# A change to a kernel

A Trainium2 kernel in raw Bass. Each change is traced through the code before it is run; then its result is given, and at the end why.

## The inputs

From the reference program:

~~~python
kernel_name = 'mk_adaln_d1_jaxref_r4_297c4b'
~~~

The reference program's inputs, by name, type and shape:

~~~text
L0_attn_hidden_states: float32 [2, 2048, 256]
L0_attn_ln_gamma: float32 [256]
L0_attn_ln_beta: float32 [256]
L0_attn_W_qkv: float32 [768, 256]
L0_attn_b_qkv: float32 [768]
L0_attn_W_out: float32 [256, 256]
L0_attn_b_out: float32 [256]
L0_ffn_gate_w: float32 [8, 256]
L0_ffn_gate_b: float32 [8]
L0_ffn_w1: float32 [8, 256, 256]
L0_ffn_b1: float32 [8, 256]
L0_ffn_w2: float32 [8, 256, 256]
L0_ffn_b2: float32 [8, 256]
L0_ffn_w3: float32 [8, 256, 256]
L0_ffn_b3: float32 [8, 256]
L0_c: float32 [2, 256]
L0_wmod: float32 [256, 1536]
~~~

## The kernel

This version passes the check below. Parts that the changes do not touch are left out, as marked.

~~~python
import concourse.bass as bass
from concourse import mybir
from contextlib import ExitStack
P = 128
B, S, H = 2, 2048, 256
HEADS, HD = 16, 16
EXPERTS = 8
EPS = 1e-5
FLOOR = 0.25
KC = H // P
CHUNK = 512
CHUNKS = S // CHUNK
TILES = CHUNK // P
STILES = S // P
HEADROWS = B * HEADS
# ... lines 16 to 20 left out
C_COND, C_BQK, C_LNG, C_LNB = 0, 4, 8, 10
# ... lines 22 to 24 left out
R_BV, R_BO, R_GB = 0, H, 2 * H
NROWS = 2 * H + EXPERTS
SA, CA, GA, SB_, CB, GB = range(6)
M_CA, M_SA, M_GA, M_GB = range(4)
def build(nc, x, cols, rows, wmod, wqkv_t, wout_t, gate_t, w1, w2, w3, b3, ident, ident_b, out):
    f32, f32r, bf16, u32 = mybir.dt.float32, mybir.dt.float32r, mybir.dt.bfloat16, mybir.dt.uint32
    ALU, ACT, AX = mybir.AluOpType, mybir.ActivationFunctionType, mybir.AxisListType
    ds = bass.ds
# ... lines 33 to 35 left out
    def sem(name):
        return ctx.enter_context(nc.semaphore(name))
    with ctx:
        q_parts = nc.dram_tensor("q_parts", [PARTS, HEADROWS * HD, S], bf16, kind="Internal").ap()
        k_parts = nc.dram_tensor("k_parts", [PARTS, HEADROWS * HD, S], bf16, kind="Internal").ap()
        xs = sb("xs", [P, B, STILES, H])
        cs = sb("cs", [P, NCOLS])
        rs = sb("rs", [P, NROWS])
        mod = sb("mod", [P, B, 4, H])
        gah = sb("gah", [P, B, 2, H])
        mean1 = sb("mean1", [P, B, STILES])
        rstd1 = sb("rstd1", [P, B, STILES])
        modc = sb("modc", [P, 2, KC, B])
        wout = sb("wout", [P, KC, H])
        gatew = sb("gatew", [P, KC, EXPERTS])
        b3s = sb("b3s", [EXPERTS, H])
        idf = sb("idf", [P, P])
        idb = sb("idb", [P, P], bf16)
        cw = sb("cw", [P, B, STILES, EXPERTS])
        small = sb("small", [P, 384])
        raw = sb("raw", [P, 3, KC, H])
        exb = sb("exb", [P, 2, 2 * KC])
        t3 = sb("t3", [P, 4 * TILES * H])
        at = [0]
# ... lines 60 to 70 stand in the diff
        mneg = piece(4)
        mres = piece(4)
        mres2 = piece(4)
        sig = piece(4)
        free_at_first = piece(3)
        ctx_sum = [piece(TILES * (HD + 1)).rearrange("p (t n) -> p t n", t=TILES) for _ in range(2)]
        rec = [piece(4) for _ in range(B)]
        logits = sb("logits", [P, B, STILES, EXPERTS])
        mparts = [sb(f"mparts{n}", [P, PARTS, TILES], bf16) for n in range(2)]
        mrows = [sb(f"mrows{n}", [PARTS * TILES, P], bf16) for n in range(2)]
        b3g = sb("b3g", [EXPERTS, B, H])
        early = ExitStack()
        def sb_early(name, shape, dt=f32):
            return early.enter_context(nc.sbuf_tensor(name, shape, dt))
        vall = sb_early("vall", [P, HEADROWS * STILES * HD])
        pall = sb_early("pall", [P, STILES * CHUNK])
        q6 = sb_early("q6", [P, 2, S], bf16)
        k6 = sb_early("k6", [P, 2, S], bf16)
# ... lines 89 to 94 stand in the diff
            return late.enter_context(nc.sbuf_tensor(name, shape, dt))
        ht_h = sb_late("ht_h", [P, KC, B, S], f32r)
        ht_l = sb_late("ht_l", [P, KC, B, S], f32r)
        wx_h = sb_late("wx_h", [P, 2, 4, KC, H], f32r)
        wx_l = sb_late("wx_l", [P, 2, 4, KC, H], f32r)
        with nc.sbuf_tensor("call", [P, HEADROWS * STILES * HD], f32) as call:
            pass
        hid_h = sb_late("hid_h", [P, 2, B, KC, CHUNK], f32r)
        hid_l = sb_late("hid_l", [P, 2, B, KC, CHUNK], f32r)
# ... lines 104 to 108 left out
        h_tile = s1[:, 0].rearrange("p b (t f) -> p b t f", f=H)
        y_tile = s1[:, 1].rearrange("p b (t f) -> p b t f", f=H)
        xn_t = s1[:, 2].rearrange("p b (k s) -> p b k s", k=KC)
        wm = call[:, 4096:4096 + KC * 6 * H].rearrange("p (k n) -> p k n", k=KC)
        qk_f = pall[:, 0:4 * CHUNK].rearrange("p (o s) -> p o s", o=4)
        parts = pall[:, 4 * CHUNK:].bitcast(bf16).rearrange("p (b o r s) -> p b o r s", b=B, o=4, r=PARTS)
        rest = acc_sb
        prob = pall[:, :].rearrange("p (k s) -> p k s", s=CHUNK)
        t3v = t3[:, :].rearrange("p (u n) -> p u n", u=4)
        k6f = k6[:, :, :].bitcast(f32)
        wqkv = t3[:, 2 * TILES * H:2 * TILES * H + KC * 3 * H].rearrange("p (k n) -> p k n", k=KC)
        c_tile = [k6f[:, b].rearrange("p (t f) -> p t f", f=H) for b in range(B)]
        z_tile = [t3v[:, b].rearrange("p (t f) -> p t f", f=H) for b in range(B)]
        hc_t = ctx_t = [t3v[:, 2 + b].rearrange("p (k s) -> p k s", k=KC) for b in range(B)]
        cwt = [t3v[0:EXPERTS, 2 + n, 0:CHUNK] for n in range(2)]
        h_full = t3v[:, 0].rearrange("p (n s) -> p n s", n=2)
        cond_b = t3v[:, 0, 0:KC * B * P].rearrange("p (k b n) -> p k b n", k=KC, b=B)
        gtmp = t3v[:, 1, 0:2 * H].rearrange("p (a n) -> p a n", a=2)
# ... lines 127 to 133 stand in the diff
        BACK = [4, 2, 4] + [3] * 12 + [2]
        SCORE, ST = 0, 3
        acc_ps = ps[:, ACC, :]
        ctx_ps = ps[:, MISC, :].rearrange("p (t g n) -> p t g n", t=TILES, g=4)
        mt_ps = ps[0:PARTS * TILES, MISC, 0:P // 2].bitcast(bf16)
        cols_in = sem("cols_in")
        const_in = sem("const_in")
        x_in = [sem(f"x_in{n}") for n in range(2)]
# ... lines 142 to 147 left out
        dve_step = sem("dve_step")
        pool_step = sem("pool_step")
        var_ready = sem("var_ready")
        std_ready = sem("std_ready")
# ... lines 152 to 154 left out
        xr_done = sem("xr_done")
# ... lines 156 to 185 left out
        proj_mm = sem("proj_mm")
        proj_read = sem("proj_read")
        z_ready = sem("z_ready")
        ht_mm = sem("ht_mm")
        ht_ready = sem("ht_ready")
        gate_mm = sem("gate_mm")
        gl_read = sem("gl_read")
        logits_less = sem("logits_less")
        gate_exp = sem("gate_exp")
        cw_done = sem("cw_done")
        cwt_mm = sem("cwt_mm")
# ... lines 197 to 202 stand in the diff
        w_split = sem("w_split")
        h_mm = sem("h_mm")
        relu_out = sem("relu_out")
        low_out = sem("low_out")
        l3_mm = sem("l3_mm")
        l3_out = sem("l3_out")
        o_out = [sem(f"o_out{b}") for b in range(B)]
        CONSTS = 7 * 16
        STEPS = HEADROWS * CHUNKS
# ... lines 212 to 214 left out
        def wait_apart(eng, semaphore, value):
            eng.wait_ge(semaphore, value)
            eng.nop(nofuse=True)
        def on_two(ap, n):
            return ap.unsqueeze(1).to_broadcast([P, n, ap.shape[1]])
        block = ctx.enter_context(nc.Block())
        @block.sync
        def _(sp):
            sp.dma_start(cs[:, :], cols).then_inc(cols_in, 16)
            xv = x.rearrange("b (t p) f -> p b t f", p=P)
            for c in range(CHUNKS):
                for b in range(B):
                    t = ds(c * TILES, TILES)
                    sp.dma_start(xs[:, b, t, :], xv[:, b, t, :]).then_inc(x_in[c > 0], 16)
                if c == 0:
# ... lines 230 to 232 left out
                    sp.dma_start(wout[:, :, :], wout_t.rearrange("(k p) n -> p k n", p=P)).then_inc(const_in, 16)
# ... lines 234 to 237 left out
            with sp.Fori(0, CHUNKS) as c:
                for b in range(B):
                    sp.wait_ge(parts_ready, c * (4 * B) + 4 * (b + 1))
                    for o in range(4):
                        row = (b * KC + o % KC) * P
                        dst = (q_parts, k_parts)[o // KC][:, row:row + P, ds(c * CHUNK, CHUNK)]
                        sp.dma_start(dst.rearrange("r p s -> p r s"), parts[:, b, o]).then_inc(parts_out[b], 16)
            def load_head(g, s):
                for term, (qr, kr) in enumerate(((0, 0), (0, 1), (0, 2), (1, 0), (1, 1), (2, 0))):
                    for dst, src, r in ((q6, q_parts, qr), (k6, k_parts, kr)):
                        sp.dma_start(dst[term * HD:(term + 1) * HD, s, :],
                                     src[r, ds(g * HD, HD), :]).then_inc(head_in[s], 16)
            def load_m(n, par, s, c):
                sp.wait_ge(mt_copied, n + 1)
                for r in range(PARTS):
                    sp.dma_start(q6[TROWS + r:TROWS + r + 1, s, c * CHUNK:(c + 1) * CHUNK],
# ... lines 254 to 270 left out
            with sp.Fori(1, HEADROWS // 2 - 1) as i:
                steps(i, False, False)
            steps(HEADROWS // 2 - 1, False, True)
# ... lines 274 to 277 left out
            with sp.Fori(1, EXPERTS) as e:
# ... lines 279 to 281 left out
            for c in range(CHUNKS):
                for b in range(B):
                    sp.wait_ge(l3_out, 4 * (FLAT - CHUNKS + c + 1) + 2 * (b + 1))
                    t = ds(c * TILES, TILES)
                    sp.dma_start(ov[:, b, t, :], xs[:, b, t, :]).then_inc(o_out[b], 16)
# ... lines 287 to 289 left out
        def _(pe):
# ... lines 291 to 293 left out
            for b in range(B):
                for n in range(3):
                    for k in range(KC):
                        last = mm(ps[:, 3 * b + n, :], cond_b[:, k, b, :], wm[:, k, n * CHUNK:(n + 1) * CHUNK],
                                  start=(k == 0), stop=(k == KC - 1))
            for kind, blk in enumerate((SB_, CB)):
                for f in range(KC):
                    for k in range(KC):
                        col = (kind * KC + f) * B
                        last = mm(ps[:, 6, col:col + B], wm[:, k, blk * H + f * P:blk * H + (f + 1) * P],
# ... lines 304 to 307 left out
            def project(c, first):
                for b in range(B):
# ... lines 310 to 312 left out
                    for k in range(KC):
                        for t in range(TILES):
                            last = nc.tensor.transpose(ps[:, k, t * P:(t + 1) * P],
                                                       y_tile[:, b, t, k * P:(k + 1) * P], idf[:, :])
                    last.then_inc(xt_mm, 1)
                for b in range(B):
                    pe.wait_ge(xn_ready, c * (2 * B) + 2 * (b + 1))
                    for o in range(4):
                        if not (first and b == 0):
                            pe.wait_ge(part1_ready, c * (4 * B) + (4 * b + o - 3))
                        for k in range(KC):
                            last = mm(ps[:, 2 + o, :], wqkv[:, k, o * P:(o + 1) * P], xn_t[:, b, k, :],
                                      start=(k == 0), stop=(k == KC - 1))
                        last.then_inc(qk_mm, 1)
                    for u in range(2):
                        if not (first and b == 0):
                            pe.wait_ge(v_ready, c * (2 * B) + (2 * b + u - 1))
                        for t in (2 * u, 2 * u + 1):
                            for k in range(KC):
                                last = mm(ps[:, 6 + u, (t % 2) * H:(t % 2 + 1) * H],
                                          xn_t[:, b, k, t * P:(t + 1) * P], wqkv[:, k, 2 * H:3 * H],
# ... lines 334 to 336 left out
            with pe.Fori(1, CHUNKS) as c:
                project(c, False)
            def scores(n, s, c, u):
# ... lines 340 to 342 left out
                q0 = c * CHUNK + t * P
                mm(ps[:, SCORE + RING[u], :], q6[0:TROWS, s, q0:q0 + P],
                   k6[0:TROWS, s, kb * CHUNK:(kb + 1) * CHUNK], start=True, stop=True).then_inc(scores_mm, 1)
# ... lines 346 to 349 left out
            def pv(n, s, q):
# ... lines 351 to 353 left out
                for j in range(4):
                    k = 4 * q + j
                    last = mm(ps[32 * j:32 * (j + 1), ACC, :], vs[:, s, k, :], prob[:, k, :],
                              start=(q == 0), stop=(q == QUADS - 1))
                last.then_inc(pv_mm, 1)
            def ctx_out(n, par):
                pe.wait_ge(acc_out, n + 1)
                for t in range(TILES):
                    last = nc.tensor.transpose(ps[:, MISC, t * P:(t + 1) * P], acc_sb[:, par, t * P:(t + 1) * P],
                                               idf[:, :])
                last.then_inc(ctx_mm, 1)
            def steps(i, first, last):
                for s in range(2):
                    for c in range(CHUNKS):
# ... lines 368 to 376 left out
                        for q in range(QUADS):
                            for j in range(4):
# ... lines 379 to 381 left out
                                mm(ps[:, ST + RING[k], :], k6[0:TROWS + PARTS, s, k * P:(k + 1) * P],
                                   q6[0:TROWS + PARTS, s, c * CHUNK:(c + 1) * CHUNK],
# ... lines 384 to 411 left out
            with pe.Fori(1, HEADROWS // 2 - 1) as i:
                steps(i, False, False)
            steps(HEADROWS // 2 - 1, False, True)
# ... lines 415 to 417 left out
            def front(c, first):
                for b in range(B):
# ... lines 420 to 424 left out
                    for k in range(KC):
                        for t in range(TILES):
                            last = nc.tensor.transpose(ps[:, k, t * P:(t + 1) * P],
                                                       c_tile[b][:, t, k * P:(k + 1) * P], idf[:, :])
                    last.then_inc(ct_mm, 1)
                for b in range(B):
                    pe.wait_ge(ct_ready, c * (2 * B) + 2 * (b + 1))
                    if not first:
                        pe.wait_ge(proj_read, c * B + (b - 1))
# ... lines 434 to 440 stand in the diff
                for b in range(B):
                    pe.wait_ge(z_ready, c * B + (b + 1))
                    if not (first and b == 0):
                        pe.wait_ge(ht_ready, c * (2 * B) + 2 * b)
                    for k in range(KC):
                        for t in range(TILES):
                            last = nc.tensor.transpose(ps[:, 6 + k, t * P:(t + 1) * P],
                                                       z_tile[b][:, t, k * P:(k + 1) * P], idf[:, :])
                    last.then_inc(ht_mm, 1)
                for b in range(B):
                    pe.wait_ge(ht_ready, c * (2 * B) + 2 * (b + 1))
                    for t in range(TILES):
                        for k in range(KC):
                            last = mm(ps[:, b, t * EXPERTS:(t + 1) * EXPERTS],
# ... lines 455 to 460 stand in the diff
            with pe.Fori(1, CHUNKS - 1) as c:
# ... lines 462 to 482 stand in the diff
                for k in range(KC):
                    for a, m in ((0, 0), (1, 0), (0, 1)):
                        last = mm(o, stationary[a](k), moving[m](k), start=(n == 0), stop=(n == 3 * KC - 1))
                        n += 1
                return last
            pe.wait_ge(ht_low, B * KC * CHUNKS)
            with pe.Fori(0, EXPERTS // 2) as e2:
                for s in range(2):
                    wait_apart(pe, w_split, e2 * 2 + (s + 1))
                    with pe.Fori(0, CHUNKS) as c:
                        f = e2 * (2 * CHUNKS) + c + s * CHUNKS
                        for b in range(B):
                            for fo in range(KC):
                                pe.wait_ge(relu_out, f * 8 + (2 * b + fo + 1))
                                three(ps[:, 2 * b + fo, :],
                                      [lambda k, w=w: w[:, s, 0, k, fo * P:(fo + 1) * P] for w in (wx_h, wx_l)],
                                      [lambda k, h=h: h[:, k, b, ds(c * CHUNK, CHUNK)] for h in (ht_h, ht_l)]
                                      ).then_inc(h_mm, 1)
                        for b in range(B):
                            pe.wait_ge(low_out, f * 8 + (2 * b + 4))
                            for fo in range(KC):
                                three(ps[:, 2 * b + fo, :],
                                      [lambda k, w=w: w[:, s, 1, k, fo * P:(fo + 1) * P] for w in (wx_h, wx_l)],
                                      [lambda k, h=h: h[:, 0, b, k, :] for h in (hid_h, hid_l)]).then_inc(h_mm, 1)
                        for b in range(B):
                            pe.wait_ge(low_out, f * 8 + (4 + 2 * b + 4))
                            for u in range(2):
                                pe.wait_ge(l3_out, f * 4 + (2 * b + u + 1))
                                for t in (2 * u, 2 * u + 1):
                                    last = three(ps[:, 4 + 2 * b + u, (t % 2) * H:(t % 2 + 1) * H],
# ... lines 513 to 517 left out
        def _(act):
            act.wait_ge(cols_in, 16)
            nc.scalar.activation(sig, cs[:, C_COND:C_COND + 4], ACT.Exp, scale=-1.0).then_inc(sig_done, 1)
            act.wait_ge(const_in, CONSTS)
            def root(nth, b):
                act.wait_ge(var_ready, nth + 1)
                nc.scalar.activation(std[b], var[b], ACT.Sqrt).then_inc(std_ready, 1)
            def transposed(c, b):
                act.wait_ge(xt_mm, c * B + (b + 1))
                for k in range(KC):
                    nc.scalar.activation(xn_t[:, b, k, :], ps[:, k, :], ACT.Identity,
                                         scale=cs[:, C_LNG + k:C_LNG + k + 1],
                                         bias=cs[:, C_LNB + k:C_LNB + k + 1]).then_inc(xn_ready, 1)
            def projected(c, b, first):
                if not first:
                    act.wait_ge(parts_out[b], c * (16 * 4))
                for o in range(4):
# ... lines 535 to 537 left out
                    bias = cs[:, C_BQK + o:C_BQK + o + 1]
                    nc.scalar.activation(qk_f[:, o, :], ps[:, 2 + o, :], ACT.Identity, bias=bias)
                    nc.scalar.activation(parts[:, b, o, 0, :], ps[:, 2 + o, :], ACT.Identity,
                                         bias=bias).then_inc(part1_ready, 1)
            def pair(c, first, last):
                nth = c * (2 * B) + 2 * B
                transposed(c, 0)
                transposed(c, 1)
                for b in range(B):
                    if not last:
                        root(nth + b, b)
                for b in range(B):
                    projected(c, b, first)
                    if not last:
                        root(nth + (B + b), b)
# ... lines 553 to 555 left out
            with act.Fori(1, CHUNKS - 1) as c:
                pair(c, False, False)
            pair(CHUNKS - 1, False, True)
            def acc_copy(n, par):
                act.wait_ge(pv_mm, (n + 1) * QUADS)
                nc.scalar.activation(acc_sb[:, par, :], acc_ps, ACT.Copy).then_inc(acc_out, 1)
            def m_copy(n, par, fresh, in_place):
# ... lines 563 to 565 left out
                nc.scalar.activation(mrows[par][:, :], mt_ps, ACT.Copy).then_inc(mt_copied, 1)
            def steps(i, first, last):
                for s in range(2):
                    for c in range(CHUNKS):
                        n = i * (2 * CHUNKS) + (s * CHUNKS + c)
                        step0 = first and s == 0 and c == 0
                        for k in range(STILES):
# ... lines 573 to 575 left out
                            nc.scalar.activation(prob[:, k, :], ps[:, ST + RING[k], :], ACT.Exp,
                                                 scale=HD ** -0.5).then_inc(exp_done, 1)
# ... lines 578 to 589 left out
            with act.Fori(1, HEADROWS // 2 - 1) as i:
                steps(i, False, False)
            steps(HEADROWS // 2 - 1, False, True)
# ... lines 593 to 595 left out
            def front(c):
                for b in range(B):
                    if not (isinstance(c, int) and c == 0):
                        wait_apart(act, ct_mm, (c - 1) * B + (b + 1))
                    nc.scalar.activation(c_tile[b].rearrange("p t (h d) -> p h t d", d=HD),
                                         ctx_h[:, b, :, ds(c * TILES, TILES), :], ACT.Copy).then_inc(c_copied, 1)
                for b in range(B):
                    act.wait_ge(ct_mm, c * B + (b + 1))
                    if not (isinstance(c, int) and c < 2):
                        act.wait_ge(gate_mm, (c - 2) * B + (b + 1))
                        act.wait_ge(ht_low, (c - 2) * (B * KC) + KC * (b + 1))
# ... lines 607 to 623 stand in the diff
            with act.Fori(1, CHUNKS - 1) as c:
                front(c + 1)
                back(c)
# ... lines 627 to 632 stand in the diff
                    act.wait_ge(b3_mm, m - 1)
                nc.scalar.activation(cwt[m % 2], ps[0:EXPERTS, 6 + m % 2, :], ACT.Copy).then_inc(cwt_ready, 1)
            act.wait_ge(acc_init, B * CHUNKS)
            with act.Fori(0, EXPERTS // 2) as e2:
                for s in range(2):
                    with act.Fori(0, CHUNKS) as c:
                        f = e2 * (2 * CHUNKS) + c + s * CHUNKS
                        for j in range(8):
                            l, b, fo = j // 4, j // 2 % 2, j % 2
                            bank, bias = ps[:, 2 * b + fo, :], exb[:, s, KC * l + fo:KC * l + fo + 1]
                            act.wait_ge(h_mm, f * 8 + (j + 1))
                            nc.scalar.activation(hid_h[:, l, b, fo, :], bank, ACT.Relu, bias=bias)
                            act.wait_ge(low_out, f * 8 + (j + 1))
                            nc.scalar.activation(h_full[:, j % 2, :], bank, ACT.Relu,
                                                 bias=bias).then_inc(relu_out, 1)
        @block.vector
        def _(dve):
            v = nc.vector
            count = [0]
            def step(ins):
                ins.then_inc(dve_step, 1)
                count[0] += 1
                dve.wait_ge(dve_step, count[0])
            v.memset(vs[:, :, :, :], 0.0).then_inc(dve_step, 1)
            v.memset(k6[96:128, :, :], 1.0)
            dve.wait_ge(dve_step, 1)
            count[0] = 1
            v.memset(vs[:, :, :, HD:HD + 1], 1.0).then_inc(fixed_done, 1)
            dve.wait_ge(cols_in, 16)
            dve.wait_ge(sig_done, 1)
            step(v.tensor_scalar(mneg, sig, 1.0, None, ALU.add))
            step(v.reciprocal(mres, mneg))
            step(v.tensor_tensor(silu, mres, cs[:, C_COND:C_COND + 4], ALU.mult))
            for k in range(KC):
                v.tensor_copy(cond_b[:, k], silu[:, k * B:(k + 1) * B].unsqueeze(2).to_broadcast([P, B, P])
# ... lines 668 to 693 stand in the diff
                return xs[:, b, ds(t, 1), :].rearrange("p t f -> p (t f)")
            def first_norm(c, b, at):
                normalise(lambda t: x_tile(b, c * TILES + t), b, at, c * (2 * B) + b)
                v.tensor_copy(mean1[:, b, ds(c * TILES, TILES)], mv[b][:, :, 0])
                v.tensor_copy(rstd1[:, b, ds(c * TILES, TILES)], rstd[b])
                for t in range(TILES):
                    last = centred(h_tile[:, b, t, :], x_tile(b, c * TILES + t), b, t)
                last.then_inc(ln1_done, 1)
            def second_norm(c, b, at):
                wait_apart(dve, h_ready, c * B + (b + 1))
                normalise(lambda t: h_tile[:, b, t, :], b, at, c * (2 * B) + (B + b))
                for t in range(TILES):
                    last = centred(y_tile[:, b, t, :], h_tile[:, b, t, :], b, t)
                last.then_inc(y_ready, 1)
            def split(c, b, at):
                for o in range(4):
                    dve.wait_ge(rest_ready, c * (4 * B) + (4 * b + o + 1))
                    v.tensor_copy(parts[:, b, o, 1, :], rest[:, o % 2, :]).then_inc(dve_step, 1)
                    dve.wait_ge(dve_step, at + o + 1)
                    v.tensor_tensor(parts[:, b, o, 2, :], rest[:, o % 2, :], parts[:, b, o, 1, :],
                                    ALU.subtract).then_inc(parts_ready, 1)
                for u in range(2):
                    dve.wait_ge(v_mm, c * (2 * B) + (2 * b + u + 1))
                    v.tensor_tensor(
                        v_heads[:, b * HEADS:(b + 1) * HEADS, ds(c * TILES + 2 * u, 2), :].rearrange(
                            "p h t d -> p t h d"),
                        ps[:, 6 + u, :].rearrange("p (t h d) -> p t h d", t=2, d=HD),
                        on_two(rs[:, R_BV:R_BV + H], 2).rearrange("p t (h d) -> p t h d", d=HD),
                        ALU.add).then_inc(v_ready, 1)
            NORMS, SPLITS = 2 * B * LN, B * 4
            def pair(c, at, last):
                if not last:
                    for b in range(B):
                        first_norm(c + 1, b, at + b * LN)
                at += 0 if last else B * LN
                for b in range(B):
                    split(c, b, at)
                    at += 4
                    if not last:
                        second_norm(c + 1, b, at)
                        at += LN
            dve.wait_ge(x_in[0], 16 * B)
            base = count[0]
            for b in range(B):
                first_norm(0, b, base + b * LN)
            count[0] = base + B * LN
            dve.wait_ge(mod_mm, 1)
            dve.wait_ge(const_in, CONSTS)
            for b in range(B):
                def blk(i):
                    return ps[:, 3 * b + i // 2, (i % 2) * H:(i % 2 + 1) * H]
                v.tensor_scalar(mod[:, b, M_CA], blk(CA), 1.0, None, ALU.add)
                v.tensor_copy(mod[:, b, M_SA], blk(SA))
                for m, i in ((M_GA, GA), (M_GB, GB)):
                    v.tensor_scalar(gtmp[:, 0], blk(i), 0.0, 2.0, ALU.is_ge, ALU.mult)
                    step(v.tensor_scalar(gtmp[:, 1], blk(i), -1.0, FLOOR, ALU.mult, ALU.max))
                    step(v.tensor_tensor(gtmp[:, 1], blk(i), gtmp[:, 1], ALU.max))
                    step(v.scalar_tensor_tensor(mod[:, b, m], gtmp[:, 0], -1.0, gtmp[:, 1], ALU.add, ALU.mult))
                v.tensor_tensor(gah[:, b, 0], mod[:, b, M_GA], mod[:, b, M_CA], ALU.mult)
                step(v.tensor_tensor(gtmp[:, 0], mod[:, b, M_SA], rs[:, R_BO:R_BO + H], ALU.add))
                step(v.tensor_tensor(gah[:, b, 1], gtmp[:, 0], mod[:, b, M_GA], ALU.mult))
                v.tensor_tensor(b3g[:, b], b3s[:, :], mod[0:EXPERTS, b, M_GB], ALU.mult)
            cview = ps[:, 6, 0:2 * KC * B].rearrange("p (m k b) -> p m k b", m=2, k=KC)
            v.tensor_copy(modc[:, 0], cview[:, 0])
            v.tensor_scalar(modc[:, 1], cview[:, 1], 1.0, None, ALU.add).then_inc(mod_done, 1)
            dve.wait_ge(mod_done, 1)
            dve.wait_ge(x_in[1], 16 * B * (CHUNKS - 1))
            base = count[0]
            for b in range(B):
                second_norm(0, b, base + b * LN)
            base += B * LN
            with dve.Fori(0, CHUNKS - 1) as c:
                pair(c, c * (NORMS + SPLITS) + base, False)
            base += (NORMS + SPLITS) * (CHUNKS - 1)
            pair(CHUNKS - 1, base, True)
            base += SPLITS
            def maximum(n, par, o):
# ... lines 771 to 773 left out
                v.tensor_reduce(mx[par][:, o // 4, o % 4:o % 4 + 1], ps[:, SCORE + RING[o], :],
# ... lines 775 to 780 left out
            def context_sum(n, par):
# ... lines 782 to 784 left out
                v.tensor_reduce(ctx_sum[par], ctx_ps[:, :, :, 0:HD + 1].rearrange("p t g n -> p t n g"),
                                AX.X, ALU.add).then_inc(ctx_read, 1)
            def context_rec(n, par):
                dve.wait_ge(ctx_read, n + 1)
                v.reciprocal(rec[par], ctx_sum[par][:, :, HD]).then_inc(rec_ready, 1)
# ... lines 790 to 805 left out
                    maximum(n, n, o)
                if n == 0:
                    top(0, 0, True)
            steps(0, True, False)
            with dve.Fori(1, HEADROWS // 2 - 1) as i:
                steps(i, False, False)
            steps(HEADROWS // 2 - 1, False, True)
# ... lines 813 to 850 stand in the diff
            def over(a):
                return a.unsqueeze(2).to_broadcast(wide)
            iota = on_two(cs[:, C_IOTA:C_IOTA + EXPERTS], NT)
            left, where, one, two = gate_t5
            top, at_top, total, inv = gate_s
            dve.wait_ge(gl_read, B * CHUNKS)
            step(v.tensor_reduce(top, gate_p, AX.X, ALU.max))
            v.tensor_tensor(gate_p, gate_p, over(top), ALU.subtract).then_inc(logits_less, 1)
            dve.wait_ge(gate_exp, 1)
            step(v.tensor_reduce(total, gate_p, AX.X, ALU.add))
            step(v.reciprocal(inv, total))
            step(v.tensor_tensor(left, gate_p, over(inv), ALU.mult))
            step(v.tensor_copy(gate_p, left))
            for chosen in (one, two):
                step(v.tensor_reduce(top, left, AX.X, ALU.max))
                step(v.tensor_tensor(where, left, over(top), ALU.is_lt))
                step(v.scalar_tensor_tensor(where, where, float(EXPERTS), iota, ALU.mult, ALU.add))
                step(v.tensor_reduce(at_top, where, AX.X, ALU.min))
                step(v.tensor_tensor(chosen, iota, over(at_top), ALU.is_equal))
                if chosen is one:
                    step(v.scalar_tensor_tensor(left, one, -2.0, left, ALU.mult, ALU.add))
            v.tensor_tensor(one, one, gate_p[:, :, 0:1].to_broadcast(wide), ALU.mult)
            step(v.tensor_tensor(two, two, gate_p[:, :, 1:2].to_broadcast(wide), ALU.mult))
            v.tensor_tensor(cw[:, :, :, :].rearrange("p b t e -> p (b t) e"), one, two,
                            ALU.add).then_inc(cw_done, 1)
            for m in range(B * CHUNKS):
                b, c = m // CHUNKS, m % CHUNKS
                dve.wait_ge(b3_mm, m + 1)
                for u in range(2):
                    xt = xs[:, b, c * TILES + 2 * u:c * TILES + 2 * u + 2, :]
                    last = v.tensor_tensor(xt, xt, ps[:, 2 + 2 * (m % 2) + u, :].rearrange(
                        "p (t f) -> p t f", f=H), ALU.add)
                last.then_inc(acc_init, 1)
            dve.wait_ge(acc_init, B * CHUNKS)
# ... lines 885 to 887 left out
            with dve.Fori(0, EXPERTS // 2) as e2:
                for s in range(2):
                    with dve.Fori(0, CHUNKS) as c:
                        f = e2 * (2 * CHUNKS) + c + s * CHUNKS
                        for j in range(8):
                            l, b, fo = j // 4, j // 2 % 2, j % 2
                            dve.wait_ge(relu_out, f * 8 + (4 + j + 1))
                            v.tensor_tensor(hid_l[:, l, b, fo, :], h_full[:, j % 2, :],
                                            hid_h[:, l, b, fo, :].bitcast(f32), ALU.subtract).then_inc(low_out, 1)
                        for b in range(B):
                            for u in range(2):
                                dve.wait_ge(l3_mm, f * 4 + (2 * b + u + 1))
                                for t in (2 * u, 2 * u + 1):
                                    tile = xs[:, b, ds(c * TILES + t, 1), :].rearrange("p t f -> p (t f)")
                                    w = cw[:, b, ds(c * TILES + t, 1), ds(e2 * 2 + s, 1)].rearrange(
                                        "p t e -> p (t e)")
                                    last = v.scalar_tensor_tensor(
                                        tile, ps[:, 4 + 2 * b + u, (t % 2) * H:(t % 2 + 1) * H], w, tile,
                                        ALU.mult, ALU.add)
                                last.then_inc(l3_out, 1)
        @block.gpsimd
        def _(pool):
            g = nc.gpsimd
            pool.wait_ge(mod_done, 1)
            def modulate(c, b, at):
                h = h_tile[:, b]
                pool.wait_ge(ln1_done, c * B + (b + 1))
                g.tensor_tensor(h, h, on_two(mod[:, b, M_CA], TILES), ALU.mult).then_inc(pool_step, 1)
                pool.wait_ge(pool_step, at + 1)
                g.tensor_tensor(h, h, on_two(mod[:, b, M_SA], TILES), ALU.add).then_inc(h_ready, 1)
            def leave(c, b, first):
                for o in range(4):
# ... lines 920 to 922 left out
                    g.tensor_tensor(rest[:, o % 2, :], qk_f[:, o, :], parts[:, b, o, 0, :],
                                    ALU.subtract).then_inc(rest_ready, 1)
# ... lines 925 to 932 left out
            with pool.Fori(1, CHUNKS - 1) as c:
                pair(c, False, False)
            pair(CHUNKS - 1, False, True)
            base = B * CHUNKS
            def stage_v(gi, s):
                g.tensor_copy(vs[:, s, :, 0:HD], v_heads[:, ds(gi, 1), :, :].rearrange(
                    "p g t d -> p (g t) d")).then_inc(v_staged, 1)
            def residual(i):
                for b in range(B):
                    x_t = xs[:, b, ds(i * 1, 1), :].rearrange("p t f -> p (t f)")
                    r = xr[:, b]
                    wide = [P, H]
                    chain = ((r, x_t, mean1[:, b, ds(i * 1, 1)].to_broadcast(wide), ALU.subtract),
                             (r, r, rstd1[:, b, ds(i * 1, 1)].to_broadcast(wide), ALU.mult),
                             (r, r, gah[:, b, 0], ALU.mult), (r, r, gah[:, b, 1], ALU.add))
# ... lines 948 to 950 left out
                    ins = g.tensor_tensor(x_t, x_t, r, ALU.add)
                ins.then_inc(xr_done, 1)
            STEP = 5
            def m_prepare(n, par, fresh):
                at = n * STEP + base
# ... lines 956 to 959 left out
                g.tensor_scalar(mneg, mtop[par], -1.0, None, ALU.mult).then_inc(pool_step, 1)
                wait_apart(pool, pool_step, at + 1)
                g.tensor_copy(pa[:, 0, :], mneg).then_inc(pool_step, 1)
                pool.wait_ge(pool_step, at + 2)
                g.tensor_tensor(mres, mneg, pa[:, 0, :], ALU.subtract).then_inc(pool_step, 1)
                wait_apart(pool, pool_step, at + 3)
                g.tensor_copy(pa[:, 1, :], mres).then_inc(pool_step, 1)
                pool.wait_ge(pool_step, at + 4)
                g.tensor_tensor(mres2, mres, pa[:, 1, :], ALU.subtract).then_inc(pool_step, 1)
                wait_apart(pool, pool_step, at + 5)
                g.tensor_copy(pa[:, 2, :], mres2).then_inc(m_parts, 1)
            def context(n, par):
                wait_apart(pool, rec_ready, n + 1)
                g.tensor_tensor(ctx_q[:, ds(n * TILES, TILES), :], ctx_sum[par][:, :, 0:HD],
                                rec[par].unsqueeze(2).to_broadcast([P, TILES, HD]),
                                ALU.mult).then_inc(ctx_done, 1)
# ... lines 976 to 983 left out
                        if not (last and s == 1 and c == CHUNKS - 1):
                            m_prepare(n + 1, (c + 1) % 2, first and s == 0 and c == 0)
                        if not (first and s == 0 and c < 2):
                            context(n - 2, c % 2)
                        if s == 0 and c == 2:
                            residual(i)
            pool.wait_ge(v_ready, 2 * B * CHUNKS)
# ... lines 991 to 1002 stand in the diff
                wait_apart(pool, raw_in, (e + 1) * (3 * 16))
                g.tensor_copy(exb[:, s, :], cs[:, ds(C_EB + e * (2 * KC), 2 * KC)])
                n = 0
                for slot in range(2):
                    g.tensor_copy(wx_h[:, s, slot], raw[:, slot]).then_inc(w_step, 1)
                    wait_apart(pool, w_step, at + (n + 1))
                    g.tensor_tensor(wx_l[:, s, slot], raw[:, slot], wx_h[:, s, slot].bitcast(f32),
                                    ALU.subtract).then_inc(w_step, 1)
                    n += 2
                for b in range(B):
                    pool.wait_ge(w_step, at + n)
                    g.tensor_tensor(w3g, raw[:, 2], on_two(mod[:, b, M_GB], KC), ALU.mult).then_inc(w_step, 1)
                    wait_apart(pool, w_step, at + (n + 1))
                    g.tensor_copy(wx_h[:, s, 2 + b], w3g).then_inc(w_step, 1)
                    pool.wait_ge(w_step, at + (n + 2))
                    g.tensor_tensor(wx_l[:, s, 2 + b], w3g, wx_h[:, s, 2 + b].bitcast(f32),
                                    ALU.subtract).then_inc(w_split if b else w_step, 1)
# ... lines 1020 to 1028 stand in the diff
def kernel(**inputs):
    import ml_dtypes
    import numpy as np
    from concourse import bacc
    from concourse.bass_utils import run_bass_kernel_spmd
    a = {n.replace("L0_", ""): np.asarray(v) for n, v in inputs.items()}
    def columns(v):
        return v.reshape(-1, KC, P).transpose(2, 0, 1).reshape(P, -1)
# ... lines 1037 to 1039 left out
    cols = np.concatenate([cond, columns(a["attn_b_qkv"][:2 * H]), columns(a["attn_ln_gamma"]),
                           columns(a["attn_ln_beta"]), columns(np.stack([a["ffn_b1"], a["ffn_b2"]], axis=1)),
                           repeated(np.arange(EXPERTS, dtype=np.float32))], axis=1)
    rows = np.concatenate([repeated(a["attn_b_qkv"][2 * H:]), repeated(a["attn_b_out"]),
# ... lines 1044 to 1055 left out
    out = nc.dram_tensor("out", (B, S, H), mybir.dt.float32, kind="ExternalOutput").ap()
    build(nc, out=out, **aps)
    return run_bass_kernel_spmd(nc, [arrays], core_ids=[0]).results[0]["out"]
~~~

## The check

Each version is built for the chip and then run in the instruction-level simulator with its race detector on. The run must end, and the outputs must be finite and agree with the reference within bounds. A version can fail by a data race, a semaphore race, a deadlock, NaN or inf, wrong values, a read of memory that it has not written, or a refusal by the build. The simulator fills memory that was never written with NaN and refuses most reads of bytes that still belong to an earlier tile.

## Change 1, to the kernel above

~~~diff
--- before.py
+++ after.py
@@ -60,11 +60,11 @@
         def piece(n):
             at[0] += n
             return small[:, at[0] - n:at[0]]
-        stats = [piece(TILES * 6).rearrange("p (t n) -> p t n", n=6) for _ in range(B)]
-        mv = [piece(TILES * 2).rearrange("p (t n) -> p t n", n=2) for _ in range(B)]
-        rstd = [piece(TILES) for _ in range(B)]
-        var = [piece(TILES) for _ in range(B)]
-        std = [piece(TILES) for _ in range(B)]
+        stats2 = piece(B * TILES * 6).rearrange("p (t n) -> p t n", n=6)
+        mv2 = piece(B * TILES * 2).rearrange("p (t n) -> p t n", n=2)
+        rstd2, var2, std2 = (piece(B * TILES) for _ in range(3))
+        stats, mv, rstd, var, std = ([a[:, b * TILES:(b + 1) * TILES] for b in range(B)]
+                                     for a in (stats2, mv2, rstd2, var2, std2))
         mx = [piece(16).rearrange("p (t n) -> p t n", n=4) for _ in range(2)]
         silu = piece(4)
         mtop = [piece(4) for _ in range(2)]
@@ -89,6 +89,7 @@
         vs = sb_early("vs", [P, 2, STILES, VW])
         acc_sb = sb_early("acc_sb", [P, 2, CHUNK])
         xr = sb_early("xr", [P, B, H])
+        wog = sb_early("wog", [P, B, KC, H])
         early.close()
         late = ExitStack()
         def sb_late(name, shape, dt=f32):
@@ -127,7 +128,7 @@
         gate_t5 = [t3v[:, 0, n * 256:(n + 1) * 256].rearrange("p (t e) -> p t e", e=EXPERTS) for n in range(4)]
         gate_p = logits[:, :, :, :].rearrange("p b t e -> p (b t) e")
         gate_s = [t3v[:, 1, n * 32:(n + 1) * 32] for n in range(4)]
-        w3g = t3v[:, 1, 0:KC * H].rearrange("p (k f) -> p k f", k=KC)
+        w3g = gah[:, 0, :, :]
         ps = ctx.enter_context(nc.psum_tensor("ps", [P, 8, CHUNK], f32))
         MISC, ACC = 7, 6
         RING = [u % 3 for u in range(15)] + [1]
@@ -197,6 +198,8 @@
         cwt_ready = sem("cwt_ready")
         b3_mm = sem("b3_mm")
         acc_init = sem("acc_init")
+        wog_ready = sem("wog_ready")
+        ht_high = sem("ht_high")
         ht_low = sem("ht_low")
         raw_in = sem("raw_in")
         w_step = sem("w_step")
@@ -434,7 +437,7 @@
                     for t in range(TILES):
                         for k in range(KC):
                             last = mm(ps[:, 2 + 2 * b + t // 2, (t % 2) * H:(t % 2 + 1) * H],
-                                      ctx_t[b][:, k, t * P:(t + 1) * P], wout[:, k, :],
+                                      ctx_t[b][:, k, t * P:(t + 1) * P], wog[:, b, k, :],
                                       start=(k == 0), stop=(k == KC - 1))
                     last.then_inc(proj_mm, 1)
             def back(c, first):
@@ -455,6 +458,7 @@
                                       hc_t[b][:, k, t * P:(t + 1) * P], gatew[:, k, :],
                                       start=(k == 0), stop=(k == KC - 1))
                     last.then_inc(gate_mm, 1)
+            pe.wait_ge(wog_ready, B)
             front(0, True)
             front(1, False)
             back(0, True)
@@ -462,21 +466,25 @@
                 front(c + 1, False)
                 back(c, False)
             back(CHUNKS - 1, False)
-            for m in range(B * CHUNKS):
+            def cw_transpose(m):
                 b, c = m // CHUNKS, m % CHUNKS
-                pe.wait_ge(cw_done, 1)
                 if m >= 2:
                     pe.wait_ge(cwt_ready, m - 1)
                 for t in range(TILES):
                     last = nc.tensor.transpose(ps[0:EXPERTS, 6 + m % 2, t * P:(t + 1) * P],
                                                cw[:, b, c * TILES + t, :], idf[:, :])
                 last.then_inc(cwt_mm, 1)
+            pe.wait_ge(cw_done, 1)
+            cw_transpose(0)
+            for m in range(B * CHUNKS):
+                if m + 1 < B * CHUNKS:
+                    cw_transpose(m + 1)
                 pe.wait_ge(cwt_ready, m + 1)
                 if m >= 2:
                     pe.wait_ge(acc_init, m - 1)
                 for t in range(TILES):
                     last = mm(ps[:, 2 + 2 * (m % 2) + t // 2, (t % 2) * H:(t % 2 + 1) * H],
-                              cwt[m % 2][:, t * P:(t + 1) * P], b3g[:, b, :], start=True, stop=True)
+                              cwt[m % 2][:, t * P:(t + 1) * P], b3g[:, m // CHUNKS, :], start=True, stop=True)
                 last.then_inc(b3_mm, 1)
             def three(o, stationary, moving):
                 n = 0
@@ -607,17 +615,18 @@
                     for k in range(KC):
                         nc.scalar.activation(ctx_t[b][:, k, :], ps[:, k, :], ACT.Copy).then_inc(ct_ready, 1)
             def back(c):
-                for b in range(B):
-                    act.wait_ge(var_ready, c * B + (2 * B * CHUNKS + b + 1))
-                    nc.scalar.activation(std[b], var[b], ACT.Sqrt).then_inc(std_ready, 1)
+                act.wait_ge(var_ready, c + (2 * B * CHUNKS + 1))
+                nc.scalar.activation(std2, var2, ACT.Sqrt).then_inc(std_ready, 1)
                 for b in range(B):
                     wait_apart(act, ht_mm, c * B + (b + 1))
                     for k in range(KC):
-                        args = dict(bias=modc[:, 0, k, b:b + 1], scale=modc[:, 1, k, b:b + 1])
-                        nc.scalar.activation(ht_h[:, k, b, ds(c * CHUNK, CHUNK)], ps[:, 6 + k, :],
-                                             ACT.Identity, **args)
                         nc.scalar.activation(hc_t[b][:, k, :], ps[:, 6 + k, :], ACT.Identity,
-                                             **args).then_inc(ht_ready, 1)
+                                             bias=modc[:, 0, k, b:b + 1],
+                                             scale=modc[:, 1, k, b:b + 1]).then_inc(ht_ready, 1)
+                    wait_apart(act, ht_ready, c * (B * KC) + (b + 1) * KC)
+                    for k in range(KC):
+                        nc.scalar.activation(ht_h[:, k, b, ds(c * CHUNK, CHUNK)], hc_t[b][:, k, :],
+                                             ACT.Copy).then_inc(ht_high, 1)
             front(0)
             front(1)
             back(0)
@@ -627,6 +636,7 @@
             back(CHUNKS - 1)
             act.wait_ge(logits_less, 1)
             nc.scalar.activation(gate_p, gate_p, ACT.Exp).then_inc(gate_exp, 1)
+            act.wait_ge(ht_low, B * KC * CHUNKS)
             for m in range(B * CHUNKS):
                 act.wait_ge(cwt_mm, m + 1)
                 if m >= 2:
@@ -668,26 +678,33 @@
                               ).then_inc(cond_done, 1)
             LN = 7
             def normalise(src, b, at, nth):
-                for t in range(TILES):
-                    last = v.bn_stats(stats[b][:, t, :], src(t))
+                if b is None:
+                    st, ag, rt, vr, sd = stats2, mv2, rstd2, var2, std2
+                else:
+                    st, ag, rt, vr, sd = stats[b], mv[b], rstd[b], var[b], std[b]
+                tiles = B * TILES if b is None else TILES
+                for t in range(tiles):
+                    last = v.bn_stats(st[:, t, :], src(t))
                 last.then_inc(dve_step, 1)
                 wait_apart(dve, dve_step, at + 1)
-                for t in range(TILES):
-                    last = v.bn_aggr(mv[b][:, t, :], stats[b][:, t, :])
+                for t in range(tiles):
+                    last = v.bn_aggr(ag[:, t, :], st[:, t, :])
                 last.then_inc(dve_step, 1)
                 dve.wait_ge(dve_step, at + 2)
-                v.tensor_scalar(var[b], mv[b][:, :, 1], EPS, None, ALU.add).then_inc(var_ready, 1)
+                v.tensor_scalar(vr, ag[:, :, 1], EPS, None, ALU.add).then_inc(var_ready, 1)
                 dve.wait_ge(std_ready, nth + 1)
-                v.reciprocal(rstd[b], std[b]).then_inc(dve_step, 1)
+                v.reciprocal(rt, sd).then_inc(dve_step, 1)
                 dve.wait_ge(dve_step, at + 3)
-                v.tensor_tensor(std[b], rstd[b], rstd[b], ALU.mult).then_inc(dve_step, 1)
+                v.tensor_tensor(sd, rt, rt, ALU.mult).then_inc(dve_step, 1)
                 dve.wait_ge(dve_step, at + 4)
-                v.tensor_tensor(std[b], std[b], var[b], ALU.mult).then_inc(dve_step, 1)
+                v.tensor_tensor(sd, sd, vr, ALU.mult).then_inc(dve_step, 1)
                 dve.wait_ge(dve_step, at + 5)
-                v.tensor_scalar(std[b], std[b], -0.5, 1.5, ALU.mult, ALU.add).then_inc(dve_step, 1)
+                v.tensor_scalar(sd, sd, -0.5, 1.5, ALU.mult, ALU.add).then_inc(dve_step, 1)
                 dve.wait_ge(dve_step, at + 6)
-                v.tensor_tensor(rstd[b], rstd[b], std[b], ALU.mult).then_inc(dve_step, 1)
+                v.tensor_tensor(rt, rt, sd, ALU.mult).then_inc(dve_step, 1)
                 dve.wait_ge(dve_step, at + 7)
+            def normalise_pair(src, at, nth):
+                normalise(lambda t: src(t // TILES, t % TILES), None, at, nth)
             def centred(dst, src, b, t):
                 return v.tensor_scalar(dst, src, mv[b][:, t, 0:1], rstd[b][:, t:t + 1], ALU.subtract, ALU.mult)
             def x_tile(b, t):
@@ -813,38 +830,34 @@
             for n in (STEPS - 2, STEPS - 1):
                 context_sum(n, n % 2)
                 context_rec(n, n % 2)
-            def proj_add(c, b, at):
-                dve.wait_ge(proj_mm, c * B + (b + 1))
-                for u in range(2):
-                    last = v.tensor_tensor(z_tile[b][:, 2 * u:2 * u + 2, :],
-                                           ps[:, 2 + 2 * b + u, :].rearrange("p (t f) -> p t f", f=H),
-                                           on_two(mod[:, b, M_GA], 2), ALU.mult)
-                last.then_inc(proj_read, 1)
-                dve.wait_ge(proj_read, c * B + (b + 1))
-                xt = xs[:, b, ds(c * TILES, TILES), :]
-                v.tensor_tensor(xt, xt, z_tile[b], ALU.add).then_inc(dve_step, 1)
-                wait_apart(dve, dve_step, at + 1)
-                normalise(lambda t: x_tile(b, c * TILES + t), b, at + 1, c * B + (2 * B * CHUNKS + b))
-                for t in range(TILES):
-                    last = centred(z_tile[b][:, t, :], x_tile(b, c * TILES + t), b, t)
-                last.then_inc(z_ready, 1)
-            per = B * (1 + LN)
-            dve.wait_ge(xr_done, HEADROWS // 2)
-            with dve.Fori(0, CHUNKS) as c:
-                for b in range(B):
-                    proj_add(c, b, c * per + (base + b * (1 + LN)))
-                for b in range(B):
-                    for k in range(KC):
-                        dve.wait_ge(ht_ready, c * (B * KC) + (b * KC + k + 1))
-                        t = ds(c * CHUNK, CHUNK)
-                        v.tensor_tensor(ht_l[:, k, b, t], hc_t[b][:, k, :], ht_h[:, k, b, t].bitcast(f32),
-                                        ALU.subtract).then_inc(ht_low, 1)
+            def proj_add(c, at):
+                for b in range(B):
+                    dve.wait_ge(proj_mm, c * B + (b + 1))
+                    for u in range(2):
+                        xt = xs[:, b, ds(c * TILES + 2 * u, 2), :]
+                        last = v.tensor_tensor(xt, xt, ps[:, 2 + 2 * b + u, :].rearrange("p (t f) -> p t f", f=H),
+                                               ALU.add)
+                    last.then_inc(proj_read, 1)
+                wait_apart(dve, proj_read, c * B + B)
+                normalise_pair(lambda b, t: x_tile(b, c * TILES + t), at, c + 2 * B * CHUNKS)
+                for b in range(B):
+                    for t in range(TILES):
+                        last = centred(z_tile[b][:, t, :], x_tile(b, c * TILES + t), b, t)
+                    last.then_inc(z_ready, 1)
+            def gate_logits(c):
                 for b in range(B):
                     dve.wait_ge(gate_mm, c * B + (b + 1))
                     v.tensor_tensor(logits[:, b, ds(c * TILES, TILES), :],
                                     ps[:, b, 0:TILES * EXPERTS].rearrange("p (t e) -> p t e", e=EXPERTS),
                                     on_two(rs[:, R_GB:R_GB + EXPERTS], TILES), ALU.add).then_inc(gl_read, 1)
-            base += per * CHUNKS
+            dve.wait_ge(xr_done, HEADROWS // 2)
+            proj_add(0, base)
+            with dve.Fori(1, CHUNKS) as c:
+                gate_logits(c - 1)
+                wait_apart(dve, ht_mm, c * B)
+                proj_add(c, c * LN + base)
+            gate_logits(CHUNKS - 1)
+            base += LN * CHUNKS
             count[0] = base
             NT = B * STILES
             wide = [P, NT, EXPERTS]
@@ -991,12 +1004,21 @@
             pool.wait_ge(fixed_done, 1)
             stage_v(0, 0)
             m_prepare(0, 0, True)
+            for b in range(B):
+                g.tensor_tensor(wog[:, b], wout[:, :, :], on_two(mod[:, b, M_GA], KC), ALU.mult).then_inc(wog_ready, 1)
             steps(0, True, False)
             with pool.Fori(1, HEADROWS // 2 - 1) as i:
                 steps(i, False, False)
             steps(HEADROWS // 2 - 1, False, True)
             for n in (STEPS - 2, STEPS - 1):
                 context(n, n % 2)
+            with pool.Fori(0, CHUNKS) as c:
+                for b in range(B):
+                    for k in range(KC):
+                        pool.wait_ge(ht_high, c * (B * KC) + (b * KC + k + 1))
+                        t = ds(c * CHUNK, CHUNK)
+                        g.tensor_tensor(ht_l[:, k, b, t], hc_t[b][:, k, :], ht_h[:, k, b, t].bitcast(f32),
+                                        ALU.subtract).then_inc(ht_low, 1)
             def split_expert(e, s, at):
                 if not (isinstance(e, int) and e < 2):
                     wait_apart(pool, l3_mm, (e - 1) * (4 * CHUNKS))
@@ -1020,9 +1042,9 @@
                     n += 3
             PER = 9
             pool.wait_ge(ctx_done, STEPS)
-            pool.wait_ge(acc_init, B * CHUNKS)
-            for e in range(2):
-                split_expert(e, e, e * PER)
+            split_expert(0, 0, 0)
+            pool.wait_ge(proj_mm, B * CHUNKS)
+            split_expert(1, 1, PER)
             with pool.Fori(1, EXPERTS // 2) as e2:
                 for s in range(2):
                     split_expert(e2 * 2 + s, s, e2 * (2 * PER) + s * PER)
~~~

### Trace

1. The diff, hunk by hunk:
- `small` pieces: `stats2`, `mv2`, `rstd2`, `var2`, `std2` are joined, with per-`b` slices. The total size is the same.
- `wog` [P,2,2,256] f32 is added after `xr` in the early stack (4096 B per partition).
- `w3g` moves from `t3v[:, 1]` to `gah[:, 0]`.
- New semaphores: `wog_ready`, `ht_high`.
- PE: the projection reads `wog`; there is one `wog_ready` wait; the `cw` transposes run one ahead (banks 6/7, `cwt_ready`, `acc_init`).
- ACT `back`: one Sqrt over both batches; `hc_t` comes from PSUM; `ht_h` is copied from `hc_t` and increments `ht_high`; a wait on all of `ht_low` precedes the `cwt` copies.
- DVE: the projection is added directly into `xs`, the normalisation is joined, `gate_logits` is separate, and `ht_l` is removed.
- Pool: computes `wog` and then `ht_l` in a loop; `split_expert(0)` now follows the wait on `ctx_done`, and `split_expert(1)` the wait on `proj_mm`.

2. Do the joined statistics keep shapes and counts? `stats2` is [P,8,6], and slices `0:4` and `4:8` are the old views. The first phase produces 2·B·CHUNKS = 16 `var_ready` counts. The new phase gives one per chunk: DVE passes `nth = c + 16` and waits `std_ready >= c + 17`, while ACT waits `var_ready >= c + 17`. For c = 0 that is 17, for c = 3 it is 20. `LN` = 7 steps per chunk match `c * LN + base` and `base += LN * CHUNKS`. The counts agree.

3. Where does `wog` lie? Early offsets, taking `VW` = 32 from the 32-row outputs `ps[32 * j:32 * (j + 1), ACC, :]`: vall 0, pall 32768, q6 65536, k6 73728, vs 81920, acc_sb 86016, xr 90112, wog 92160 to 96256. Late offsets: ht_h 0, ht_l 32768, wx_h 65536, wx_l 81920 to 98304, call from 98304. So `wog` sits inside `wx_l` for s = 1 (90112 to 98304) and does not reach `call`. The definition of `s1` is left out, so its place is not judged.

4. Can the split overwrite live data? Expert 0 writes wx_h 65536 to 73728 (old q6) and wx_l 81920 to 90112 (old vs and acc_sb). `pool.wait_ge(ctx_done, STEPS)` follows all attention reads of those. Expert 1 writes over k6 (`c_tile`), xr and wog. `pool.wait_ge(proj_mm, B * CHUNKS)` follows the last `wog` matmul and, in PE order, the last `c_tile` transpose. Matmuls complete in program order by the Trainium skill's TensorE page. Both are closed.

5. Is `wog` legal and written in time? Pool reads `wout` and `mod`, both in SBUF. DVE waits `const_in` before `mod_done`, and Pool waits `mod_done`. PE waits `wog_ready >= 2`. `mod` holds the same value on every partition, since `cond_b` is broadcast over its columns, so scaling the columns of `wout` equals scaling the product. `gah[:, 0]` as `w3g` has shape [P,2,256]; its last readers are Pool's own `residual` calls, which Pool's wait `ctx_done >= STEPS` covers.

6. DVE and PSUM. Chunk c reads banks 2 to 5 after `proj_mm`. PE's `proj_read, c * B + (b - 1)` guards reuse: for c = 1, b = 0 it needs 1, which is batch 0 of chunk 0. `z_tile` is rewritten after `ht_mm >= c * B`: for c = 1 that is 2, all transposes of chunk 0. Bank b for the gate in PE `back(3)` is guarded through `z_ready` of chunk 3, issued by DVE after `gate_logits(2)`. No cycle appears: DVE at c = 1 needs only PE `back(0)`, which follows `front(1)`, whose banks need only the `proj_read` values of chunk 0. The waits in lines 420 to 424 are left out.

7. The `cw` transposes. `cw_transpose(m + 1)` writes bank 6 + (m + 1) % 2 after `cwt_ready >= m`, meaning copy m - 1 of that same bank is done. For m = 1, transpose 2 goes to bank 6 after `cwt_ready >= 1`. ACT's copy m waits `b3_mm >= m - 1`. PE issues that matmul earlier, so there is no deadlock.

8. Who reads `hc_t` now, and what holds back its overwrite? `hc_t` and `ctx_t` are the single buffer `t3v[:, 2 + b]`. Readers of `hc_t` are the gate matmuls, ACT's `ht_h` copy, and now Pool's `g.tensor_tensor(ht_l[:, k, b, t], hc_t[b][:, k, :], ...)`. ACT writes it in the order front0, front1, back0, front2, back1, front3, back2, back3.
- back0 over ctx of chunk 1: `ht_mm` of chunk 0 comes after PE's projection of chunk 1. Ordered.
- front2 over hc of chunk 0: `act.wait_ge(gate_mm, ...)` and `act.wait_ge(ht_low, (c - 2) * (B * KC) + KC * (b + 1))`, for b = 0 `ht_low >= 2`. Ordered with Pool.
- back1 over ctx of chunk 2, and front3 over hc of chunk 1 (`ht_low >= 6` and 8), are likewise ordered.
- back2 over ctx of chunk 3: ordered by PE.
- back3 over hc of chunk 2: no front lies between them. This is the remaining place.

9. Follow back3. ACT waits `var_ready >= 20` and `ht_mm >= 7` for b = 0, then writes `hc_t[0]`. For Pool's reads of chunk 2 to be complete, `ht_low >= 10` would have to be implied for b = 0. `var_ready` 20 comes from DVE after `gate_logits(2)`, `ht_mm` and `proj_mm`. `ht_mm` 7 comes from PE after `z_ready` 7 and, in order, gate matmul 2. None of these consumes `ht_low` of chunk 2. In the old code DVE made `ht_low` for chunk 2 before its own chunk 3 z, so `z_ready` and then `ht_mm` carried the order. Moving the subtraction to Pool removed that path.

10. Could another line restore it? ACT's `wait_apart(act, ht_ready, ...)` covers only ACT's own writes. ACT's `act.wait_ge(ht_low, B * KC * CHUNKS)` comes after `back(CHUNKS - 1)`. PE's wait on the full `ht_low` comes before the experts, later still. The last `front` wait on `ht_low` is for chunk 1. The hidden PE `front` lines precede back2, where ACT has not yet made chunk 2's `ht_high`, so a wait there on chunk 2 could not even complete. Pool reading `hc_t[b]` of chunk 2 and ACT writing `hc_t[b]` of chunk 3 are therefore unordered.

11. Weighing. Spaces, counts, `wog`, `w3g` and the transposes hold on the printed lines. The missing order in step 9 exists on every schedule, whether or not timing makes the values wrong, so a race detector should report it first: a write on ACT against a read on Pool in `t3`. Wrong values would be only a timing-dependent consequence. The forecast is a data race.

Verdict before the run: it fails with a data race (chance of passing: 5 in 100).

### Result

The version failed with a data race.

~~~text
RaceCondition: Single-core race (core 0)
WRITE(t3) without proper synchronization with prior op READ(t3) which is Pool instruction #1153, but this WRITE is only synchronized with Pool instructions through #1152.
Prior Instruction I-9399 :  PL TensorTensor out=[dt.float32r@ht_l_set:R[Pool_tmp_9406][[8192, 128], [1, 512]]] in=[dt.float32@t3_set+2048:[[4096, 128], [1, 512]], dt.float32@ht_h_set:R[Pool_tmp_9404][[8192, 128], [1, 512]]] op=AluOpType.subtract  update:S[ht_low]++1
Current Instruction I-5738 : ACT Activation out=[dt.float32@t3_set+2048:[[4096, 128], [1, 512]]] in=[dt.float32@ps_set+3072:[[4096, 128], [1, 512]], dt.float32@modc_set:[[8, 128], [1, 1]], dt.float32@modc_set+4:[[8, 128], [1, 1]], 0] func=ActivationFunctionType.Identity  update:S[ht_ready]++1
~~~

## Trying a fix

Steps 8 to 10 found this fault. The ACT write at `t3` +2048 from `ps` +3072 is `hc_t[0][:, 0, :]` in `back(CHUNKS - 1)`. Pool #1153 is chunk 2's first `ht_l` subtraction; #1152 matches the `ht_low >= 8` wait in `front(3)`. ACT needs `ht_low >= 12` before `back(3)`.

~~~diff
--- before.py
+++ after.py
@@ -634,4 +634,5 @@
                 front(c + 1)
                 back(c)
+            act.wait_ge(ht_low, B * KC * (CHUNKS - 1))
             back(CHUNKS - 1)
             act.wait_ge(logits_less, 1)
~~~

Pool makes four `ht_low` counts per chunk, so 12 covers chunk 2 in both batches before ACT rewrites `hc_t`. Those counts need only `ht_high` from `back(2)`, already issued by ACT, so no cycle forms. Counts 13 to 16 follow `back(3)` and cannot race with the wait. No space or count total changes. The remaining risk is a later fault in the `cw` or expert phase that the race hid; the printed waits there hold. Chance of passing: 88 in 100.

The patched version passed the check.

The run confirms that the added wait cures the race in the simulator; the patched version was not run on a chip. It adds slightly more order than needed: "ACT needs `ht_low >= 12` before `back(3)`" is true of batch 1's writes, while batch 0 needs 10 and the Sqrt none. Their overlap with Pool is given up; waits for 10 and 12 inside the batch loop would keep it. "Need only `ht_high`" omits Pool's earlier work.

## Why change 1 failed

Engines are ordered only by semaphores, as the Trainium skill's architecture page states. A write that refills a buffer therefore needs a wait that reaches every other engine that may still be reading it.

In the passing kernel DVE did the subtraction before its own chunk 3 `z_ready`, and PE's `ht_mm` passed that order to ACT. A chip could subtract overwritten values too; it was not run there.

The trace in hindsight. Steps 8 to 10 decided it: step 8 walked the ACT order, step 9 found the missing count, and step 10 ruled out the other waits. Recounted, the `front` waits are 2 and 4 at c = 2, then 6 and 8 at c = 3; `var_ready` 20 and `ht_mm` 7 also hold.

Step 3 took `VW` = 32 by inference and left `s1` open. Steps 6 and 10 touched left-out PE lines, though step 10's argument does not depend on them. Step 6 is wrong that "DVE at c = 1 needs only PE `back(0)`". The joined normalisation there waits for `std_ready` 18 from ACT's `back(1)`, which follows ACT's `front(2)` and so needs the `ct_mm` counts of PE's `front(2)`. The printed lines show no cycle on that path either, and the patched run ended. The patched version passed with `wog`, `w3g`, the joined statistics and the transposes in place, so the check found no fault in them together; no run tested any of them alone.

To carry over. When a reader of a reused buffer moves to another engine, check every later overwrite, above all in the peeled last trip of a software pipeline, for a wait that reaches the new reader; order once carried through the old engine is gone.
